# A change to a kernel

A Trainium2 kernel in raw Bass. Each change is traced through the code before it is run; then its result is given, and at the end why.

## The inputs

The reference program's inputs, by name, type and shape:

~~~text
L0_attn_x: float32 [8, 512, 128]
L0_attn_W_qkv: float32 [3072, 128]
L0_attn_b_qkv: float32 [3072]
L0_attn_W_o: float32 [128, 1024]
L0_attn_b_o: float32 [128]
L0_ffn_gate_w: float32 [8, 128]
L0_ffn_w_up: float32 [8, 256, 128]
L0_ffn_w_down: float32 [8, 128, 256]
L0_ffn_expert_bias: float32 [8]
L1_attn_Wq: float32 [128, 128]
L1_attn_Wk: float32 [128, 128]
L1_attn_Wv: float32 [128, 128]
L1_ffn_w_gate: float32 [352, 128]
L1_ffn_w_up: float32 [352, 128]
L1_ffn_w_down: float32 [128, 352]
~~~

## The kernel

This version passes the check below. Parts that the changes do not touch are left out, as marked.

~~~python
from contextlib import ExitStack
import concourse.bass as bass
from concourse import mybir
ALU = mybir.AluOpType
ACT = mybir.ActivationFunctionType
AX = mybir.AxisListType.X
F32 = mybir.dt.float32
F32R = mybir.dt.float32r
BF16 = mybir.dt.bfloat16
I32 = mybir.dt.int32
P = 128
def macaron_kernel(nc, x_in, W_qkv, b_qkv, W_o, b_o, gate_w, w_up, w_down, expert_bias,
                   Wq, Wk, Wv, f_gate, f_up, f_down, out, stages=("moe0", "attn0", "moe1", "ffn0", "attn1", "ffn1")):
    NB, S, D = x_in.shape
    TPB = S // P
# ... lines 16 to 19 left out
    NPR = b_qkv.shape[0] // 3 // P
    DH = P // 2
    HD = NPR * P
    F = f_gate.shape[0]
# ... lines 24 to 29 left out
    assert D == P and S == 512
    ctx = ExitStack()
    with ctx:
        def sb(name, shape, dt=F32):
            return ctx.enter_context(nc.sbuf_tensor(name, shape, dt))
# ... lines 35 to 37 left out
            return ctx.enter_context(nc.semaphore(name))
        def sems(prefix, names):
            return {n: sem(f"{prefix}_{n}") for n in names.split()}
        bank = [psum(f"bank{i}", [P, 512]) for i in range(8)]
        x = sb("x_res", [P, NB * TPB, D])
        ident = sb("ident", [P, P])
        ident_bf = sb("ident_bf", [P, P], BF16)
        upT_hi = sb("upT_hi", [P, CH, P], F32R)
        upT_lo = sb("upT_lo", [P, CH, P], F32R)
        downT = sb("downT", [P, CH, D])
        gateT_hi = sb("gateT_hi", [P, NE], F32R)
        gateT_lo = sb("gateT_lo", [P, NE], F32R)
        ebias = sb("ebias", [P, NE])
        tri = sb("tri", [P, NE, NE])
        pick = sb("pick", [3 * NE, NE, P], BF16)
        minus_half = sb("minus_half", [P, TPB])
        minus_one = sb("minus_one", [P, TPB])
        magic = sb("magic", [P, 1])
        qkvT_hi = sb("qkvT_hi", [P, 3, HD], F32R)
        qkvT_lo = sb("qkvT_lo", [P, 3, HD], F32R)
        bqk = sb("bqk", [P, NPR, 3])
        bv = sb("bv", [P, HD])
        woT = sb("woT", [P, NPR, D])
        bo = sb("bo", [P, 1])
        fgT = sb("fgT", [P, F])
        fuT = sb("fuT", [P, F])
        fdT = sb("fdT", [P, FT, D])
        wqk1 = sb("wqk1", [P, 3, D])
        mask_kq = sb("mask_kq", [P, P], BF16)
        mask_qk = sb("mask_qk", [P, P], BF16)
        ROWS = [sum(S - kt * P for kt in range(k)) for k in range(TPB + 1)]
        arena = sb("arena", [P, 2 * TPB * HD + 4 * ROWS[TPB]])
        at = 0
        def carve(n):
            nonlocal at
            at += n
            return arena[:, at - n:at]
        stage = carve((2 * CH + 1 + 3 * NPR + NPR) * P).rearrange("p (t d) -> p t d", d=P)
        fstage = carve(3 * FT * P)
        fs_v, fs_e = carve(3 * FT * P), carve(3 * FT * P)
        at = 0
        v = [carve(TPB * HD).rearrange("p (t n) -> p t n", n=HD) for _ in range(2)]
        prob = [carve(2 * ROWS[TPB]).rearrange("p (h n) -> p h n", h=2) for _ in range(2)]
        at = 0
        f_x, f_xv, f_xe = carve(S), carve(S), carve(S)
        f_sg = [carve(F) for _ in range(2)]
        f_h = [carve(F) for _ in range(2)]
        f_v = [carve(F) for _ in range(2)]
        f_e = [carve(F) for _ in range(2)]
        f_q = [carve(FT * P) for _ in range(2)]
        f_xT = [carve(S), sb("f_xT1", [P, S])[:, :]]
        f_qT = [carve(FT * P).rearrange("p (c t) -> p c t", c=FT) for _ in range(2)]
        a_q = [carve(S) for _ in range(2)]
        a_k = [carve(S) for _ in range(2)]
        a_v = [carve(S).rearrange("p (t d) -> p t d", d=D) for _ in range(2)]
        a_p = [carve(S) for _ in range(2)]
        a_pT = [carve(S).rearrange("p (t d) -> p t d", d=D) for _ in range(2)]
        a_y = [carve(S) for _ in range(2)]
        NBK = 3 * FT * P // BLK
        bmax = [sb(f"bmax{i}", [P, NBK]) for i in range(2)]
        bscale = [sb(f"bscale{i}", [P, NBK]) for i in range(2)]
        bnudged = [sb(f"bnudged{i}", [P, NBK]) for i in range(2)]
        binv = [sb(f"binv{i}", [P, NBK]) for i in range(2)]
        xmax = sb("xmax", [P, S // BLK])
        xscale = sb("xscale", [P, S // BLK])
        xnudged = sb("xnudged", [P, S // BLK])
        xinv = sb("xinv", [P, S // BLK])
        a_max = [sb(f"a_max{i}", [P, 2]) for i in range(2)]
# ... lines 106 to 115 stand in the diff
        vscaled = [sb(f"vscaled{i}", [P, 2 * TPB, DH]) for i in range(2)]
        zT = [sb(f"zT{i}", [P, S]) for i in range(2)]
        mv = sb("mv", [P, TPB, 2])
        st6 = sb("st6", [P, TPB, 6])
        rstd = sb("rstd", [P, TPB])
        shift = sb("shift", [P, TPB])
        rstd_pow = sb("rstd_pow", [P, TPB])
        yn = sb("yn", [P, TPB, D])
        yT_hi = [sb(f"yT_hi{i}", [P, S], F32R) for i in range(2)]
        yT_lo = [sb(f"yT_lo{i}", [P, S], F32R) for i in range(2)]
        exp_l = sb("exp_l", [P, TPB, NE])
        den = sb("den", [P, TPB, NE])
        score = sb("score", [P, TPB, NE])
        biased = sb("biased", [P, TPB, NE])
        beats = sb("beats", [P, TPB, NE, NE])
        ties = sb("ties", [P, TPB, NE, NE])
        rank = sb("rank", [P, TPB, NE])
        wsel = sb("wsel", [P, TPB, NE])
        wrest = sb("wrest", [P, TPB, NE])
        w3 = sb("w3", [P, TPB, 3, NE], BF16)
        w3T = [sb(f"w3T{i}", [3 * NE, S], BF16) for i in range(2)]
        wb = [sb(f"wb{i}", [P, S]) for i in range(2)]
        tbuf = [sb(f"tbuf{i}", [P, S]) for i in range(3)]
        hbuf = [sb(f"hbuf{i}", [P, S]) for i in range(3)]
        oT = sb("oT", [P, S])
        load = sems("load", "x0 x up down gate bias qkv wo f w1")
        setup = sems("setup", "id_zero id consts tri pick mask tr hi lo pad fq bv bvc")
        done = sems("done", " ".join(stages))
        stored = sem("stored")
        passed = sem("passed")
        kinds = {
            "moe": "stat dch pch rstd yn yT hi lo logit expl pden srec pool redu rank w3 w3Tp w3T u t h d bc wb acc oT outT",
            "attn0": "dch stat pch rstd yn yT hi lo vp misc pq pk hiq hik loq lok s max exp inv vs z zc o oT outT",
            "ffn": "dch stat pch rstd yn yT xq xT g sg u hc0 hc1 hq hT hTc o acc pad",
            "attn1": "dch stat pch rstd yn yT yc pq qc pk kc pv vc s m max exp inv pt ptc o acc",
        }
        M = {}
        own = {}
        for name in stages:
            kind = name if name in kinds else name[:-1]
            if kind not in own:
                own[kind] = [sems(kind, kinds[kind]), 0]
            M[name] = own[kind][0] if name in kinds else tuple(own[kind])
            own[kind][1] += NPAIR
        def after(name):
            return done[stages[stages.index(name) - 1]]
        def alone(eng):
            eng.sem_inc(passed, 1)
        def weight_groups():
            flat_hi, flat_lo = (w[:, :, :].rearrange("p c n -> p (c n)") for w in (qkvT_hi, qkvT_lo))
            router = [([stage[0:NE, 2 * CH, :]], gateT_hi[:, :], gateT_lo[:, :], load["gate"], 16)]
            up = [([stage[:, 4 * g + k, :] for k in range(4)], upT_hi[:, 4 * g:4 * g + 4, :], upT_lo[:, 4 * g:4 * g + 4, :],
                   load["up"], 16) for g in range(CH // 4)]
            down = [([stage[:, CH + 4 * g + k, :] for k in range(4)], downT[:, 4 * g:4 * g + 4, :], None, load["down"], 16)
                    for g in range(CH // 4)]
            qkv = [([stage[:, Q0 + 4 * g + k, :] for k in range(4)], flat_hi[:, g * S:(g + 1) * S], flat_lo[:, g * S:(g + 1) * S],
                    load["qkv"], 48) for g in range(3 * NPR // 4)]
            wo = [([stage[:, O0 + 4 * g + k, :] for k in range(4)], woT[:, 4 * g:4 * g + 4, :], None, load["wo"], 16)
                  for g in range(NPR // 4)]
            fp4 = [([fstage[0:min(P, F - t * P), (w * FT + t) * P:(w * FT + t + 1) * P] for t in range(FT)], dst, None,
                    setup["fq"], QSTEPS) for w, dst in enumerate((fgT[:, :], fuT[:, :]))]
            fp4 += [([fstage[:, (2 * FT + t) * P:(2 * FT + t + 1) * P] for t in range(FT)], fdT[:, :, :], None,
                     setup["fq"], QSTEPS)]
            return router + up, down, qkv + wo, fp4
        QSTEPS = 10
        ACT_STEP = 6
        PARTS = [len(part) for part in ([0] * (1 + CH // 4), [0] * (CH // 4), [0] * NPR, [0] * 3)]
# ... lines 183 to 187 left out
        O0 = Q0 + 3 * NPR
        MAGIC = 1.5 * 2.0 ** 22
        def quant_steps(vec, pool, y, val, exp, q, mx, sc, nud, inv):
# ... lines 191 to 194 left out
            return [
# ... lines 196 to 201 left out
                lambda: nc.scalar.activation(exp, exp, ACT.Identity, scale=MAGIC / 2, bias=magic[:, :]),
                lambda: vec.tensor_tensor(val, val, exp, ALU.add),
                lambda: vec.tensor_tensor(val, val, exp, ALU.subtract),
                lambda: pool.tensor_tensor(qb, vb, over(sc), ALU.mult),
            ]
        def setup_sync(sp):
# ... lines 208 to 211 left out
            sp.dma_start(ebias[:, :], expert_bias.rearrange("(a e) -> a e", a=1).broadcast_to([P, NE])).then_inc(load["bias"], 16)
# ... lines 213 to 215 left out
            for c in range(3):
                sp.dma_start(stage[:, Q0 + c * NPR:Q0 + (c + 1) * NPR, :], wq[c]).then_inc(load["qkv"], 16)
            sp.dma_start(stage[:, O0:O0 + NPR, :].rearrange("p t d -> p (t d)"), W_o).then_inc(load["wo"], 16)
            sp.dma_start(x[:, TPB:, :], xt[:, TPB:, :]).then_inc(load["x"], 16)
            for w, src in enumerate((f_gate, f_up)):
                for t in range(FT):
                    rows = min(P, F - t * P)
                    sp.dma_start(fstage[0:rows, (w * FT + t) * P:(w * FT + t + 1) * P], src[t * P:t * P + rows, :])\
                      .then_inc(load["f"], 16)
            sp.dma_start(fstage[:, 2 * FT * P:2 * FT * P + F], f_down).then_inc(load["f"], 16)
            with nc.allow_non_contiguous_dma("a few hundred biases"):
                sp.dma_start(bqk[:, :, :], b_qkv.rearrange("(p r c) -> r p c", r=P, c=3)).then_inc(load["w1"], 16)
# ... lines 228 to 254 left out
        def weights_tensor(pe, part):
            for n, b, (tiles, hi, lo, ready, count) in numbered(part):
                pe.wait_ge(ready, count)
                back = 1 if part == 3 else 4
                if n >= back:
                    pe.wait_ge(setup["hi"], n - back + 1)
                    if part < 3:
                        pe.wait_ge(setup["lo"], n - back + 1)
                for k, tile in enumerate(tiles):
                    rows = tile.shape[0]
                    last = nc.tensor.transpose(b[:, k * P:k * P + rows], tile, ident[0:rows, 0:rows])
                last.then_inc(setup["tr"], 1)
        def weights_scalar(act, part):
            for n, b, (tiles, hi, lo, ready, count) in numbered(part):
                act.wait_ge(setup["tr"], n + 1)
                width = sum(t.shape[0] for t in tiles)
                nc.scalar.activation(hi, b[:, 0:width], ACT.Copy).then_inc(setup["hi"], 1)
        def weights_vector(dve, part):
            for n, b, (tiles, hi, lo, ready, count) in numbered(part):
                dve.wait_ge(setup["hi"], n + 1)
                width = sum(t.shape[0] for t in tiles)
                if lo is not None:
                    ins = nc.vector.tensor_tensor(lo, b[:, 0:width], hi.bitcast(F32), ALU.subtract)
                else:
                    ins = nc.vector.engine_nop()
                ins.then_inc(setup["lo"], 1)
# ... lines 281 to 305 left out
        def ln_norm(dve, s, T, n):
            dve.wait_ge(s["rstd"], T.of(1, n + 1))
            dve.wait_ge(s["yT"], T.of(1, n))
            for t in range(TPB):
                nc.vector.tensor_scalar(yn[:, t, :], x[:, T.tile(n, t), :], mv[:, t, 0:1], rstd[:, t:t + 1],
                                        ALU.subtract, ALU.mult).then_inc(s["yn"], 1)
        def ln_norm_scalar(act, s, T, n):
            act.wait_ge(s["rstd"], T.of(1, n + 1))
            act.wait_ge(s["yT"], T.of(1, n))
            for t in range(TPB):
                nc.scalar.activation(yn[:, t, :], x[:, T.tile(n, t), :], ACT.Identity, scale=rstd[:, t:t + 1],
                                     bias=shift[:, t:t + 1]).then_inc(s["yn"], 1)
        def ln_rstd(pool, s, T, n, rms=False, shifted=False):
# ... lines 319 to 329 left out
            link(nc.gpsimd.tensor_scalar(rstd_pow[:, :], mv[:, :, 1], LN_EPS, None, ALU.add))
# ... lines 331 to 341 left out
            link(nc.gpsimd.tensor_scalar(rstd_pow[:, :], rstd_pow[:, :], RMS_EPS, None, ALU.add))
# ... lines 343 to 345 left out
        class Turn:
            def __init__(self, i, batches=2, base=0):
                self.i, self.batches, self.base = i, batches, base
            def at(self, per, k):
                return self.i * per + (self.base * per + k)
            def of(self, per, n, k=0):
                return self.at(per * self.batches, per * n + k)
            def tile(self, n, t=0):
                return self.i * (self.batches * TPB) + (n * TPB + t)
# ... lines 355 to 358 left out
        def moe_vector(dve, name):
            s, base = M[name]
            LINKS = 8
            def prep_lo(T, n):
                dve.wait_ge(s["hi"], T.at(2, n + 1))
                nc.vector.tensor_tensor(yT_lo[n % 2][:, :], bank[7][:, :], yT_hi[n % 2][:, :].bitcast(F32),
                                        ALU.subtract).then_inc(s["lo"], 1)
# ... lines 366 to 369 left out
            def prep_rank(T, n):
# ... lines 371 to 380 left out
                nc.vector.tensor_tensor(beats[:, :, :, :], beats[:, :, :, :], ties[:, :, :, :], ALU.add).then_inc(s["dch"], 1)
                dve.wait_ge(s["dch"], T.at(2 * LINKS, base + 4))
                dve.wait_ge(s["rank"], T.at(2, n))
                nc.vector.tensor_reduce(rank[:, :, :], beats[:, :, :, :], AX, ALU.add).then_inc(s["redu"], 1)
# ... lines 385 to 390 left out
            def add_out(T, n):
                dve.wait_ge(s["outT"], T.at(2, n + 1))
                xs = x[:, bass.ds(T.tile(n), TPB), :]
                last = nc.vector.tensor_tensor(xs, xs, bank[6][:, :].rearrange("p (t d) -> p t d", d=D), ALU.add)
# ... lines 395 to 437 left out
        def moe_gpsimd(pool, name):
            s, base = M[name]
            STEPS = 6
            def prep(T, n):
# ... lines 442 to 451 left out
                nc.gpsimd.tensor_scalar(den[:, :, :], exp_l[:, :, :], 1.0, None, ALU.add).then_inc(s["pden"], 1)
# ... lines 453 to 455 left out
                nc.gpsimd.tensor_tensor(biased[:, :, :], score[:, :, :], eb, ALU.add).then_inc(s["pool"], 1)
# ... lines 457 to 463 left out
                link(nc.gpsimd.tensor_tensor(wrest[:, :, :], wsel[:, :, :], w3[:, :, 0, :], ALU.subtract))
                alone(pool)
                link(nc.gpsimd.tensor_copy(w3[:, :, 1, :], wrest[:, :, :]))
                link(nc.gpsimd.tensor_tensor(wsel[:, :, :], wrest[:, :, :], w3[:, :, 1, :], ALU.subtract))
# ... lines 468 to 474 left out
            if name == stages[0]:
                pool.wait_ge(setup["consts"], 2)
                pool.wait_ge(load["bias"], 16)
# ... lines 478 to 481 left out
        def moe_scalar(act, name):
            s, base = M[name]
            def prep_hi(T, n):
                act.wait_ge(s["yT"], T.at(2, n + 1))
                act.wait_ge(s["u"], T.at(G, max(0, (n - 1) * CH)))
                nc.scalar.activation(yT_hi[n % 2][:, :], bank[7][:, :], ACT.Copy).then_inc(s["hi"], 1)
# ... lines 488 to 491 left out
            def prep_w3T(T, n):
                act.wait_ge(s["w3Tp"], T.at(2, n + 1))
                act.wait_ge(s["bc"], T.at(2 * NE, max(0, (n - 1) * NE)))
                nc.scalar.activation(w3T[n % 2][:, :], bank[7][0:3 * NE, 0:S // 2].bitcast(BF16), ACT.Copy).then_inc(s["w3T"], 1)
            def bcast(T, e):
                act.wait_ge(s["bc"], T.at(2 * NE, e + 1))
                act.wait_ge(s["t"], T.at(G, max(0, CPE * (e - 1))))
                nc.scalar.activation(wb[e % 2][:, :], bank[5][:, :], ACT.Copy).then_inc(s["wb"], 1)
# ... lines 500 to 503 left out
            def evac(T, n):
                act.wait_ge(s["d"], T.at(G, (n + 1) * CH))
                act.wait_ge(s["outT"], T.at(2, n))
                nc.scalar.activation(oT[:, :], bank[3 + n][:, :], ACT.Copy, scale=0.5).then_inc(s["oT"], 1)
# ... lines 508 to 537 left out
        def moe_tensor(pe, name):
# ... lines 539 to 545 left out
            def prep_logits(T, n):
                pe.wait_ge(s["lo"], T.at(2, n + 1))
                for t in range(TPB):
                    o = bank[7][:, t * NE:(t + 1) * NE]
                    ts = slice(t * P, (t + 1) * P)
# ... lines 551 to 554 left out
            def prep_w3(T, n):
                pe.wait_ge(s["rank"], T.at(2, n + 1))
                pe.wait_ge(s["expl"], T.at(2, n + 1))
                dst = bank[7][0:3 * NE, 0:S // 2].bitcast(BF16)
# ... lines 559 to 568 left out
            def up(T, g):
                n, c = g // CH, g % CH
                if c == 0:
                    pe.wait_ge(s["lo"], T.at(2, n + 1))
                pe.wait_ge(s["t"], T.at(G, max(0, g - 2)))
                o = bank[g % 3][:, :]
                nc.tensor.matmul(o, upT_hi[:, c, :], yT_hi[n][:, :], start=True, stop=False)
                nc.tensor.matmul(o, upT_hi[:, c, :], yT_lo[n][:, :], start=False, stop=False)
                nc.tensor.matmul(o, upT_lo[:, c, :], yT_hi[n][:, :], start=False, stop=True).then_inc(s["u"], 1)
            def down(T, g):
                n, c = g // CH, g % CH
                pe.wait_ge(s["h"], T.at(G, g + 1))
                if c == 0:
                    pe.wait_ge(s["oT"], T.at(2, 0))
                nc.tensor.matmul(bank[3 + n][:, :], downT[:, c, :], hbuf[g % 3][:, :], start=c == 0, stop=c == CH - 1)\
                    .then_inc(s["d"], 1)
            def out_transpose(T, n):
                pe.wait_ge(s["oT"], T.at(2, n + 1))
                pe.wait_ge(s["acc"], T.at(2, n))
                for t in range(TPB):
                    last = nc.tensor.transpose(bank[6][:, t * P:(t + 1) * P], oT[:, t * P:(t + 1) * P], ident[:, :])
                last.then_inc(s["outT"], 1)
            def body(T, last):
                bcast(T, 0)
                for g in range(G):
                    for n, o in ((1, 0), (2, CH)):
                        if n == 2 and last:
                            continue
                        if g == o + 4:
                            prep_transpose(T, n)
                        if g == o + 7:
                            prep_logits(T, n)
                        if g == o + 12:
                            prep_w3(T, n)
                    up(T, g)
                    if g % CPE == CPE - 1 and g + 1 < G:
                        bcast(T, (g + 1) // CPE)
                    if g >= 2:
                        down(T, g - 2)
                    if g == CH + 3:
                        out_transpose(T, 0)
                    if name == stages[0] and last and g == G - 4:
                        weights_tensor(pe, 3)
                down(T, G - 2)
                down(T, G - 1)
                out_transpose(T, 1)
            if name == stages[0]:
                pe.wait_ge(setup["id"], 2)
            else:
                pe.wait_ge(after(name), 1)
            for part, step in enumerate((prep_transpose, prep_logits, prep_w3)):
                if name == stages[0]:
                    weights_tensor(pe, part)
                step(Turn(0, 2, base), 0)
            if name == stages[0]:
                pe.wait_ge(setup["lo"], sum(PARTS[:3]))
                pe.wait_ge(setup["pick"], 3)
            turns(pe, body, base)
        def steps(eng, batches, body, base=0):
            n = NB // batches
            body(Turn(0, batches, base), True, False)
            with eng.Fori(1, n - 1) as i:
                body(Turn(i, batches, base), False, False)
            body(Turn(n - 1, batches, base), False, True)
        def active(jj, count, first, last):
            return (jj >= 0 or not first) and jj < count
        def before(k, first):
            return max(0, k) if first else k
        G0 = 2 * NPR
# ... lines 638 to 643 stand in the diff
            def transposes(T, n, use):
                pe.wait_ge(s["yn"], T.of(TPB, n + 1))
                pe.wait_ge(s["misc"], use)
                for t in range(TPB):
                    last = nc.tensor.transpose(bank[7][:, t * P:(t + 1) * P], yn[:, t, :], ident[:, :])
                last.then_inc(s["yT"], 1)
            def v_group(T, n, j, use):
                t, half = j % TPB, j // TPB
                if j == 0:
                    pe.wait_ge(s["lo"], T.of(1, n + 1))
                pe.wait_ge(s["misc"], use)
                ts, hs = slice(t * P, (t + 1) * P), slice(half * S, (half + 1) * S)
                yh, yl = yT_hi[n % 2][:, ts], yT_lo[n % 2][:, ts]
                nc.tensor.matmul(bank[7][:, :], yh, qkvT_hi[:, 2, hs], start=True, stop=False)
                nc.tensor.matmul(bank[7][:, :], yh, qkvT_lo[:, 2, hs], start=False, stop=False)
                nc.tensor.matmul(bank[7][:, :], yl, qkvT_hi[:, 2, hs], start=False, stop=True).then_inc(s["vp"], 1)
            def project(T, g, c):
# ... lines 661 to 667 stand in the diff
                nc.tensor.matmul(o, qkvT_hi[:, c, ws], yT_lo[n % 2][:, :], start=False, stop=False)
                nc.tensor.matmul(o, qkvT_lo[:, c, ws], yT_hi[n % 2][:, :], start=False, stop=True)\
                    .then_inc(s["pk" if c else "pq"], 1)
# ... lines 671 to 686 stand in the diff
                if kt == 0:
                    pe.wait_ge(s["vs"], T.at(G0, g + 1))
                    pe.wait_ge(s["zc"], T.at(G0, g))
                for h in range(2):
                    last = nc.tensor.matmul(bank[5][h * DH:(h + 1) * DH, kt * P:S], vscaled[g % 2][:, 2 * kt + h, :],
                                            prob[g % 2][:, h, ROWS[kt]:ROWS[kt + 1]], start=kt == 0, stop=kt == TPB - 1)
                if kt == TPB - 1:
                    last.then_inc(s["z"], 1)
            def output(T, g):
                p = g % NPR
                pe.wait_ge(s["zc"], T.at(G0, g + 1))
                if p == 0:
                    pe.wait_ge(s["oT"], T.at(2, g // NPR))
                nc.tensor.matmul(bank[6][:, :], woT[:, p, :], zT[g % 2][:, :], start=p == 0, stop=p == NPR - 1)\
                    .then_inc(s["o"], 1)
            def out_transpose(T, n, use, split):
                pe.wait_ge(s["oT"], T.at(2, n + 1))
                pe.wait_ge(s["misc"], use)
                pe.wait_ge(s["lo"], T.at(2, split))
                for t in range(TPB):
                    last = nc.tensor.transpose(bank[7][:, t * P:(t + 1) * P], oT[:, t * P:(t + 1) * P], ident[:, :])
                last.then_inc(s["outT"], 1)
            def body(T, first, last_turn):
                use = 1 if first else 0
                def misc(k=1):
                    nonlocal use
                    use += k
                    return T.at(MISC, VG - 1 + use - k)
                for g in range(G0):
                    for m in range(T0):
                        scores(T, g, m, first)
                        if m == 1 and g == 2 and not first:
                            out_transpose(T, -1, misc(), 2)
                        if m == 1 and g == 1:
                            transposes(T, 1, misc(0))
                        if m == 1 and g == NPR + 1 and not last_turn:
                            transposes(T, 2, misc(0))
                        if m == 1 and g == NPR + 2:
                            out_transpose(T, 0, misc(), 2 if last_turn else 3)
                        if m == 0 and (g + 1 < G0 or not last_turn):
                            project(T, g + 1, 0)
                        if m == 2 and (g >= 2 or not first):
                            output(T, g - 2)
                        if m == 2 and (g + 1 < G0 or not last_turn):
                            project(T, g + 1, 1)
                        if m in (3, 6) and 3 <= g < 3 + VG // 2:
                            v_group(T, 1, 2 * (g - 3) + m // 6, misc())
                        if m in (3, 6) and NPR + 3 <= g < NPR + 3 + VG // 2 and not last_turn:
                            v_group(T, 2, 2 * (g - NPR - 3) + m // 6, misc())
                        if m >= T0 - TPB and (g >= 1 or not first):
                            attend(T, g - 1, m - (T0 - TPB))
                if last_turn:
                    output(T, G0 - 2)
                    for kt in range(TPB):
                        attend(T, G0 - 1, kt)
                    output(T, G0 - 1)
                    out_transpose(T, 1, misc(), 2)
                assert use == MISC + 1 - VG if last_turn else use == MISC
            pe.wait_ge(after("attn0"), 1)
            pe.wait_ge(load["w1"], 16 * 5)
            for p in range(NPR):
                last = nc.tensor.matmul(bank[p // 4][:, p % 4 * P:(p % 4 + 1) * P], bqk[:, p, 2:3].broadcast_to([P, P]),
                                        ident[:, :], start=p % 4 == 0, stop=p % 4 == 3, skip_group_check=True)
            last.then_inc(setup["bv"], 1)
            pe.wait_ge(setup["mask"], 2)
            pe.wait_ge(setup["bvc"], NPR // 4)
            transposes(Turn(0), 0, 0)
            for j in range(VG):
                v_group(Turn(0), 0, j, j)
            project(Turn(0), 0, 0)
            project(Turn(0), 0, 1)
            steps(pe, 2, body)
        def attn0_vector(dve):
            s = M["attn0"]
            def split_y(T, n):
                dve.wait_ge(s["hi"], T.of(1, n + 1))
                nc.vector.tensor_tensor(yT_lo[n % 2][:, :], bank[7][:, :], yT_hi[n % 2][:, :].bitcast(F32), ALU.subtract)\
                    .then_inc(s["lo"], 1)
            def v_bias(T, n, j):
                t, half = j % TPB, j // TPB
                dve.wait_ge(s["vp"], T.of(VG, n, j + 1))
                if j == 0:
# ... lines 769 to 780 stand in the diff
                nc.vector.tensor_reduce(nmax[g % 2][:, m:m + 1], bank[c % 3][:, 0:S - m // 2 * P], AX, ALU.max, negate=True)\
                    .then_inc(s["max"], 1)
            def inverse(T, g):
                dve.wait_ge(s["exp"], T.at(T0 * G0, T0 * (g + 1)))
                nc.vector.reciprocal(rinv[g % 2][:, :], sums[g % 2][:, :]).then_inc(s["inv"], 1)
            def add_out(T, n):
                dve.wait_ge(s["outT"], T.at(2, n + 1))
                xs = x[:, bass.ds(T.tile(n), TPB), :]
                nc.vector.tensor_tensor(xs, xs, bank[7][:, :].rearrange("p (t d) -> p t d", d=D), ALU.add)\
                    .then_inc(s["misc"], 1)
            def body(T, first, last_turn):
                for g in range(G0):
                    for m in range(T0):
                        tile_max(T, g, m)
                        if m == 1:
                            if g >= 1 or not first:
                                inverse(T, g - 1)
                            if g == 0:
                                ln_stats(dve, s, T, 1, A_LINKS)
                            if g == NPR and not last_turn:
                                ln_stats(dve, s, T, 2, A_LINKS)
                        if m == 5 and g == 0:
                            ln_norm(dve, s, T, 1)
                        if m == 5 and g == NPR and not last_turn:
                            ln_norm(dve, s, T, 2)
                        if m == 3 and g == 1:
                            split_y(T, 1)
                        if m == 3 and g == NPR + 1 and not last_turn:
                            split_y(T, 2)
                        if m == 3 and g == NPR + 2:
# ... lines 811 to 820 stand in the diff
                            v_bias(T, 2, 2 * (g - NPR - 3) + m // 7)
                if last_turn:
                    inverse(T, G0 - 1)
                    add_out(T, 1)
            dve.wait_ge(after("attn0"), 1)
            ln_stats(dve, s, Turn(0), 0, A_LINKS)
            ln_norm(dve, s, Turn(0), 0)
            dve.wait_ge(setup["bv"], 1)
            for h in range(NPR // 4):
                nc.vector.tensor_copy(bv[:, h * S:(h + 1) * S], bank[h][:, :]).then_inc(setup["bvc"], 1)
            dve.wait_ge(setup["bvc"], NPR // 4)
# ... lines 832 to 839 stand in the diff
        def attn0_scalar(act):
            s = M["attn0"]
            def round_y(T, n):
# ... lines 843 to 853 stand in the diff
                if m == 0:
                    act.wait_ge(s["z"], T.at(G0, before(g - 1, first)))
                nc.scalar.activation(prob[g % 2][:, h, ROWS[kt]:ROWS[kt + 1]], bank[c % 3][:, 0:S - kt * P], ACT.Exp,
                                     bias=nmax[g % 2][:, m:m + 1], accum_out=sums[g % 2][:, m:m + 1]).then_inc(s["exp"], 1)
            def copy_z(T, g, first):
                act.wait_ge(s["z"], T.at(G0, g + 1))
                act.wait_ge(s["o"], T.at(G0, before(g - 1, first)))
                nc.scalar.activation(zT[g % 2][:, :], bank[5][:, :], ACT.Copy).then_inc(s["zc"], 1)
            def evac(T, n):
                act.wait_ge(s["o"], T.at(G0, (n + 1) * NPR))
                act.wait_ge(s["outT"], T.at(2, n))
                nc.scalar.activation(oT[:, :], bank[6][:, :], ACT.Identity, bias=bo[:, :]).then_inc(s["oT"], 1)
            def body(T, first, last_turn):
                for g in range(G0):
                    for m in range(T0):
                        exponent(T, g, m, first)
                        if m == 0 and (g >= 2 or not first):
                            copy_z(T, g - 2, first)
                        if m == 2 and g == 1:
# ... lines 873 to 882 stand in the diff
                            evac(T, -1)
                if last_turn:
                    copy_z(T, G0 - 2, first)
                    copy_z(T, G0 - 1, first)
# ... lines 887 to 894 stand in the diff
            def scale_v(T, g, first):
                pool.wait_ge(s["inv"], T.at(G0, g + 1))
                if g % NPR == 0:
                    pool.wait_ge(s["misc"], T.at(MISC, 2 * VG if g else VG if first else VG - 1))
                vp = v[g // NPR][:, :, g % NPR * P:(g % NPR + 1) * P].rearrange("p t (h d) -> p t h d", d=DH)
                ri = rinv[g % 2][:, :].rearrange("p (t h a) -> p t h a", h=2, a=1).broadcast_to([P, TPB, 2, DH])
                nc.gpsimd.tensor_tensor(vscaled[g % 2][:, :, :].rearrange("p (t h) d -> p t h d", h=2), vp, ri, ALU.mult)\
                    .then_inc(s["vs"], 1)
            def body(T, first, last_turn):
                for g in range(G0):
                    if g == 0:
                        ln_rstd(pool, s, T, 1, rms=True)
                    if g == NPR - 1 and not last_turn:
                        scale_v(T, g, first)
                        ln_rstd(pool, s, T, 2, rms=True)
                        continue
                    scale_v(T, g, first)
            pool.wait_ge(after("attn0"), 1)
            ln_rstd(pool, s, Turn(0), 0, rms=True)
            steps(pool, 2, body)
        F_LINKS = TPB
        JF = 2 * TPB
        LAG = 3
        CHAIN = QSTEPS
        POOL_STEPS = (5, 10)
        def chain_at(T, j, k):
            return T.at(CHAIN * JF // 2, j // 2 * CHAIN + k)
        def h_steps(j):
            b = j % 2
            product = lambda: nc.vector.tensor_tensor(f_h[b], bank[2 + b][:, 0:F], f_sg[b], ALU.mult)
            return [product] + quant_steps(nc.vector, nc.gpsimd, f_h[b], f_v[b], f_e[b], f_q[b][:, 0:F],
                                           bmax[b], bscale[b], bnudged[b], binv[b])
        def x_steps():
            y = yn[:, :, :].rearrange("p t d -> p (t d)")
            return quant_steps(nc.vector, nc.gpsimd, y, f_xv, f_xe, f_x, xmax, xscale, xnudged, xinv)
        def ffn_vector(dve, name):
            s, base = M[name]
            def x_step(T, n, k):
                if k:
                    dve.wait_ge(s["xq"], T.of(QSTEPS, n, k))
                else:
                    dve.wait_ge(s["yn"], T.of(TPB, n + 1))
                x_steps()[k]().then_inc(s["xq"], 1)
            def h_step(T, j, k, first):
                if k:
                    dve.wait_ge(s[f"hc{j % 2}"], chain_at(T, j, k))
                if k == 2 and (j >= 2 or not first):
                    dve.wait_ge(s["hq"], T.at(JF, j - 1))
                h_steps(j)[k]().then_inc(s[f"hc{j % 2}"], 1)
            def add_out(T, j):
                dve.wait_ge(s["o"], T.at(JF, j + 1))
                xs = x[:, T.tile(0, j), :]
                nc.vector.scalar_tensor_tensor(xs, bank[5 + j % 2][:, 0:D], 0.5, xs, ALU.mult, ALU.add).then_inc(s["acc"], 1)
            def body(T, first, last):
                for j in range(JF + LAG + 1 if last else JF):
                    n, t = j // TPB + 1, j % TPB
                    follows = j < JF and not (last and n == 2)
                    if not last and t == TPB - 2:
                        ln_stats(dve, s, T, n + 1, F_LINKS)
                    if j < JF:
                        dve.wait_ge(s["sg"], T.at(JF, j + 1))
                        dve.wait_ge(s["u"], T.at(JF, j + 1))
                        if active(j - 2, JF, first, last):
                            dve.wait_ge(s[f"hc{j % 2}"], chain_at(T, j - 2, CHAIN))
                        h_step(T, j, 0, first)
                    if active(j - 1, JF, first, last):
                        h_step(T, j - 1, 6, first)
# ... lines 962 to 1025 left out
        def ffn_scalar(act, name):
            s, base = M[name]
            def copy_x(T, n):
                act.wait_ge(s["yT"], T.of(1, n + 1))
                act.wait_ge(s["u"], T.at(JF, max(0, (n - 1) * TPB)))
                nc.scalar.activation(f_xT[n % 2], bank[7][:, :], ACT.Copy).then_inc(s["xT"], 1)
# ... lines 1032 to 1042 left out
            def copy_h(T, j, first):
# ... lines 1044 to 1046 left out
                nc.scalar.activation(f_qT[j % 2], bank[4][:, 0:FT * P].rearrange("p (c t) -> p c t", c=FT), ACT.Copy)\
# ... lines 1048 to 1120 left out
        def attn1_tensor(pe):
# ... lines 1122 to 1128 left out
            def project(T, n, c):
                pe.wait_ge(s["yc"], T.of(1, n + 1))
                pe.wait_ge(s["kc" if c else "qc"], T.of(1, n))
                nc.tensor.matmul(bank[5 + c][:, :], wqk1[:, c, :], a_y[n % 2], start=True, stop=True)\
                    .then_inc(s["pk" if c else "pq"], 1)
# ... lines 1134 to 1151 left out
            def transpose_p(T, j, first):
# ... lines 1153 to 1155 left out
                for kt in range(j % TPB + 1):
                    last = nc.tensor.transpose(bank[2 + j % 2][:, kt * P:(kt + 1) * P], a_p[j % 2][:, kt * P:(kt + 1) * P],
                                               ident[:, :])
                last.then_inc(s["pt"], 1)
            def attend(T, j, first):
# ... lines 1161 to 1166 left out
                for kt in range(qt + 1):
                    last = nc.tensor.matmul(bank[4][:, 0:D], a_pT[j % 2][:, kt, :], a_v[n % 2][:, kt, :], start=kt == 0, stop=kt == qt)
# ... lines 1169 to 1192 left out
        def attn1_vector(dve):
            s = M["attn1"]
            def copy_k(T, n):
                dve.wait_ge(s["pk"], T.of(1, n + 1))
# ... lines 1197 to 1209 left out
            def add_out(T, j):
# ... lines 1211 to 1213 left out
                nc.vector.scalar_tensor_tensor(xs, bank[4][:, 0:D], a_inv[j % 4][:, :], xs, ALU.mult, ALU.add).then_inc(s["acc"], 1)
# ... lines 1215 to 1242 left out
        def attn1_scalar(act):
            s = M["attn1"]
            def copy_y(T, n):
                act.wait_ge(s["yT"], T.of(1, n + 1))
                nc.scalar.activation(a_y[n % 2], bank[7][:, :], ACT.Copy).then_inc(s["yc"], 1)
            def copy_q(T, n):
                act.wait_ge(s["pq"], T.of(1, n + 1))
                nc.scalar.activation(a_q[n % 2], bank[5][:, :], ACT.Copy).then_inc(s["qc"], 1)
            def exponent(T, j, first):
# ... lines 1252 to 1257 left out
                nc.scalar.activation(a_p[b][:, 0:w], bank[b][:, 0:w], ACT.Exp, scale=SCALE, bias=a_max[b][:, 1:2],
                                     accum_out=a_sum[b][:, :]).then_inc(s["exp"], 1)
            def copy_p(T, j, first):
# ... lines 1261 to 1264 left out
                nc.scalar.activation(a_pT[j % 2][:, 0:w, :], bank[2 + j % 2][:, 0:w * P].rearrange("p (t d) -> p t d", d=P),
                                     ACT.Copy).then_inc(s["ptc"], 1)
            def body(T, first, last):
                for j in range(J1 + 2 if last else J1):
                    n, qt = j // TPB + 1, j % TPB
                    if j < J1:
                        exponent(T, j, first)
                        if not (last and n == 2):
                            if qt == 1:
                                copy_y(T, n)
                            if qt == 2:
                                copy_q(T, n)
# ... lines 1277 to 1280 left out
            copy_q(Turn(0), 0)
# ... lines 1282 to 1368 left out
~~~

## The check

Each version is built for the chip and then run in the instruction-level simulator with its race detector on. The run must end, and the outputs must be finite and agree with the reference within bounds. A version can fail by a data race, a semaphore race, a deadlock, NaN or inf, wrong values, a read of memory that it has not written, or a refusal by the build. The simulator fills memory that was never written with NaN and refuses most reads of bytes that still belong to an earlier tile.

## Change 1, to the kernel above

~~~diff
--- before.py
+++ after.py
@@ -106,10 +106,9 @@
         a_sum = [sb(f"a_sum{i}", [P, 1]) for i in range(2)]
         a_inv = [sb(f"a_inv{i}", [P, 1]) for i in range(4)]
         r_ln = sb("r_ln", [P, TPB])
-        q_hi = [sb(f"q_hi{i}", [P, S], F32R) for i in range(2)]
+        q_twice = [sb(f"q_twice{i}", [P, 2, S], F32R) for i in range(2)]
+        k_parts = [sb(f"k_parts{i}", [P, 2, S], F32R) for i in range(2)]
         q_lo = [sb(f"q_lo{i}", [P, S], F32R) for i in range(2)]
-        k_hi = [sb(f"k_hi{i}", [P, S], F32R) for i in range(2)]
-        k_lo = [sb(f"k_lo{i}", [P, S], F32R) for i in range(2)]
         nmax = [sb(f"nmax{i}", [P, 2 * TPB]) for i in range(2)]
         sums = [sb(f"sums{i}", [P, 2 * TPB]) for i in range(2)]
         rinv = [sb(f"rinv{i}", [P, 2 * TPB]) for i in range(2)]
@@ -638,6 +637,10 @@
         T0 = 2 * TPB
         VG = 2 * TPB
         A_LINKS = TPB
+        HALF = [slice(0, DH), slice(DH, P)]
+        QN, KN = 3, 2
+        ACT_Q, ACT_K = (1, 2, 3), (4, 5)
+        DVE_Q, DVE_K = (2, 3, 4), (5, 6)
         MISC = 2 * (1 + VG)
         def attn0_tensor(pe):
             s = M["attn0"]
@@ -661,7 +664,11 @@
                 n, p = g // NPR, g % NPR
                 if p == 0 and c == 0:
                     pe.wait_ge(s["lo"], T.of(1, n + 1))
-                pe.wait_ge(s["lok" if c else "loq"], T.at(G0, g))
+                if c:
+                    pe.wait_ge(s["lok"], T.at(KN * G0, KN * g))
+                else:
+                    pe.wait_ge(s["loq"], T.at(QN * G0, QN * g))
+                    pe.wait_ge(s["hiq"], T.at(QN * G0, QN * g))
                 ws = slice(p * P, (p + 1) * P)
                 o = bank[3 + c][:, :]
                 nc.tensor.matmul(o, qkvT_hi[:, c, ws], yT_hi[n % 2][:, :], start=True, stop=False)
@@ -671,16 +678,15 @@
             def scores(T, g, m, first):
                 kt, h = m // 2, m % 2
                 if m == 0:
-                    pe.wait_ge(s["loq"], T.at(G0, g + 1))
-                    pe.wait_ge(s["lok"], T.at(G0, g + 1))
+                    pe.wait_ge(s["hiq"], T.at(QN * G0, QN * (g + 1)))
+                    pe.wait_ge(s["loq"], T.at(QN * G0, QN * (g + 1)))
+                    pe.wait_ge(s["lok"], T.at(KN * G0, KN * (g + 1)))
                 c = T0 * g + m
                 pe.wait_ge(s["exp"], T.at(T0 * G0, before(max(c - 2, min(c, 1) - 1), first)))
-                rows, ks, qs = slice(h * DH, (h + 1) * DH), slice(kt * P, (kt + 1) * P), slice(kt * P, S)
+                ks, qs = slice(kt * P, (kt + 1) * P), slice(kt * P, S)
                 o = bank[c % 3][:, 0:S - kt * P]
-                kh, kl, qh, ql = (t[g % 2][rows, u] for t, u in ((k_hi, ks), (k_lo, ks), (q_hi, qs), (q_lo, qs)))
-                nc.tensor.matmul(o, kh, qh, start=True, stop=False)
-                nc.tensor.matmul(o, kh, ql, start=False, stop=False)
-                nc.tensor.matmul(o, kl, qh, start=False, stop=False)
+                nc.tensor.matmul(o, k_parts[g % 2][:, h, ks], q_twice[g % 2][:, h, qs], start=True, stop=False)
+                nc.tensor.matmul(o, k_parts[g % 2][HALF[h], h, ks], q_lo[g % 2][HALF[h], qs], start=False, stop=False)
                 nc.tensor.matmul(o[:, 0:P], ident_bf[:, :], mask_kq[:, :], start=False, stop=True).then_inc(s["s"], 1)
             def attend(T, g, kt):
                 pe.wait_ge(s["exp"], T.at(T0 * G0, T0 * g + 2 * kt + 2))
@@ -769,12 +775,21 @@
                     dve.wait_ge(s["vs"], T.at(G0, max(0, (n - 1) * NPR)))
                 nc.vector.tensor_tensor(v[n % 2][:, t, half * S:(half + 1) * S], bank[7][:, :],
                                         bv[:, half * S:(half + 1) * S], ALU.add).then_inc(s["misc"], 1)
-            def split(T, g, c):
-                dve.wait_ge(s["hik" if c else "hiq"], T.at(G0, g + 1))
-                hi, lo = (k_hi, k_lo) if c else (q_hi, q_lo)
-                nc.vector.scalar_tensor_tensor(lo[g % 2][:, :], bank[3 + c][:, :], bqk[:, g % NPR, c:c + 1],
-                                               hi[g % 2][:, :].bitcast(F32), ALU.add, ALU.subtract)\
-                    .then_inc(s["lok" if c else "loq"], 1)
+            def rest_q(T, g, h):
+                hs = HALF[h]
+                dve.wait_ge(s["hiq"], T.at(QN * G0, QN * g + h + 1))
+                nc.vector.scalar_tensor_tensor(q_lo[g % 2][hs, :], bank[3][hs, :], bqk[hs, g % NPR, 0:1],
+                                               q_twice[g % 2][hs, h, :].bitcast(F32), ALU.add, ALU.subtract)\
+                    .then_inc(s["loq"], 1)
+            def copy_q(T, g):
+                dve.wait_ge(s["hiq"], T.at(QN * G0, QN * g + 2))
+                nc.vector.tensor_copy(q_twice[g % 2][HALF[0], 1, :], q_twice[g % 2][HALF[1], 1, :]).then_inc(s["loq"], 1)
+            def rest_k(T, g, h):
+                hs = HALF[h]
+                dve.wait_ge(s["hik"], T.at(KN * G0, KN * g + h + 1))
+                nc.vector.scalar_tensor_tensor(k_parts[g % 2][HALF[1 - h], h, :], bank[4][hs, :], bqk[hs, g % NPR, 1:2],
+                                               k_parts[g % 2][hs, h, :].bitcast(F32), ALU.add, ALU.subtract)\
+                    .then_inc(s["lok"], 1)
             def tile_max(T, g, m):
                 c = T0 * g + m
                 dve.wait_ge(s["s"], T.at(T0 * G0, c + 1))
@@ -811,10 +826,13 @@
                             add_out(T, 0)
                         if m == 3 and g == 2 and not first:
                             add_out(T, -1)
-                        if m == 3 and (g + 1 < G0 or not last_turn):
-                            split(T, g + 1, 0)
-                        if m == 5 and (g + 1 < G0 or not last_turn):
-                            split(T, g + 1, 1)
+                        if g + 1 < G0 or not last_turn:
+                            if m in DVE_Q[0:2]:
+                                rest_q(T, g + 1, DVE_Q.index(m))
+                            if m == DVE_Q[2]:
+                                copy_q(T, g + 1)
+                            if m in DVE_K:
+                                rest_k(T, g + 1, DVE_K.index(m))
                         if m in (4, 7) and 3 <= g < 3 + VG // 2:
                             v_bias(T, 1, 2 * (g - 3) + m // 7)
                         if m in (4, 7) and NPR + 3 <= g < NPR + 3 + VG // 2 and not last_turn:
@@ -832,8 +850,11 @@
             split_y(Turn(0), 0)
             for j in range(VG):
                 v_bias(Turn(0), 0, j)
-            split(Turn(0), 0, 0)
-            split(Turn(0), 0, 1)
+            rest_q(Turn(0), 0, 0)
+            rest_q(Turn(0), 0, 1)
+            copy_q(Turn(0), 0)
+            rest_k(Turn(0), 0, 0)
+            rest_k(Turn(0), 0, 1)
             steps(dve, 2, body)
             dve.wait_ge(s["misc"], NB * (1 + VG))
             nc.vector.engine_nop().then_inc(done["attn0"], 1)
@@ -843,11 +864,18 @@
                 act.wait_ge(s["yT"], T.of(1, n + 1))
                 act.wait_ge(s["pk"], T.at(G0, max(0, (n - 1) * NPR)))
                 nc.scalar.activation(yT_hi[n % 2][:, :], bank[7][:, :], ACT.Copy).then_inc(s["hi"], 1)
-            def rounded(T, g, c):
-                act.wait_ge(s["pk" if c else "pq"], T.at(G0, g + 1))
-                hi = k_hi if c else q_hi
-                nc.scalar.activation(hi[g % 2][:, :], bank[3 + c][:, :], ACT.Identity, bias=bqk[:, g % NPR, c:c + 1])\
-                    .then_inc(s["hik" if c else "hiq"], 1)
+            def round_q(T, g, h):
+                act.wait_ge(s["pq"], T.at(G0, g + 1))
+                nc.scalar.activation(q_twice[g % 2][HALF[h], h, :], bank[3][HALF[h], :], ACT.Identity,
+                                     bias=bqk[HALF[h], g % NPR, 0:1]).then_inc(s["hiq"], 1)
+            def copy_q(T, g):
+                act.wait_ge(s["hiq"], T.at(QN * G0, QN * g + 1))
+                nc.scalar.activation(q_twice[g % 2][HALF[1], 0, :], q_twice[g % 2][HALF[0], 0, :], ACT.Copy)\
+                    .then_inc(s["hiq"], 1)
+            def round_k(T, g, h):
+                act.wait_ge(s["pk"], T.at(G0, g + 1))
+                nc.scalar.activation(k_parts[g % 2][HALF[h], h, :], bank[4][HALF[h], :], ACT.Identity,
+                                     bias=bqk[HALF[h], g % NPR, 1:2]).then_inc(s["hik"], 1)
             def exponent(T, g, m, first):
                 c, kt, h = T0 * g + m, m // 2, m % 2
                 act.wait_ge(s["max"], T.at(T0 * G0, c + 1))
@@ -873,10 +901,13 @@
                             round_y(T, 1)
                         if m == 2 and g == NPR + 1 and not last_turn:
                             round_y(T, 2)
-                        if m == 1 and (g + 1 < G0 or not last_turn):
-                            rounded(T, g + 1, 0)
-                        if m == 3 and (g + 1 < G0 or not last_turn):
-                            rounded(T, g + 1, 1)
+                        if g + 1 < G0 or not last_turn:
+                            if m in ACT_Q[0:2]:
+                                round_q(T, g + 1, ACT_Q.index(m))
+                            if m == ACT_Q[2]:
+                                copy_q(T, g + 1)
+                            if m in ACT_K:
+                                round_k(T, g + 1, ACT_K.index(m))
                         if m == 5 and g == NPR + 1:
                             evac(T, 0)
                         if m == 5 and g == 1 and not first:
@@ -887,8 +918,11 @@
                     evac(T, 1)
             act.wait_ge(after("attn0"), 1)
             round_y(Turn(0), 0)
-            rounded(Turn(0), 0, 0)
-            rounded(Turn(0), 0, 1)
+            round_q(Turn(0), 0, 0)
+            round_q(Turn(0), 0, 1)
+            copy_q(Turn(0), 0)
+            round_k(Turn(0), 0, 0)
+            round_k(Turn(0), 0, 1)
             steps(act, 2, body)
         def attn0_gpsimd(pool):
             s = M["attn0"]
~~~

### Trace

1. Inventory.
- Allocation: `q_hi`, `k_hi`, `k_lo` go. `q_twice` and `k_parts`, each [P, 2, S] F32R in two slots, arrive, and `q_lo` stays.
- Constants: `HALF`, `QN, KN = 3, 2`, `ACT_Q`, `ACT_K`, `DVE_Q`, `DVE_K`.
- `project` (banks 3 and 4): waits are rescaled, with an added `hiq` wait.
- `scores`: waits on `hiq`, `loq`, `lok`. Three product matmuls become two, in banks `c % 3`.
- Vector: `split` becomes `rest_q`, `copy_q`, `rest_k`. Loop places are m = 2,3,4 and 5,6, and the prologue changes too.
- Scalar: `rounded` becomes `round_q`, `copy_q`, `round_k`, at m = 1,2,3 and 4,5, and in the prologue.

2. Does the algebra hold? For h=0, `k_parts[:, 0, ks]` has hi of head 0 in rows 0..63 (`round_k`, `HALF[h], h`) and lo of head 0 in rows 64..127 (`rest_k`, `HALF[1 - h], h`). `q_twice[:, 0, qs]` has q hi in 0..63 and its copy in 64..127 (scalar `copy_q`). The K=128 contraction gives kh·qh + kl·qh. The second matmul uses `k_parts[HALF[0], 0, ks]` = kh with `q_lo[HALF[0]]`.
For h=1, hi lies in 64..127, and lo and the Vector copy lie in 0..63. The second matmul takes rows 64..127 of both operands. These are the three old products, so the values agree.

3. Is every byte written before its first read? `q_twice` has four pieces: [0..63,0] by round_q(0), [64..127,1] by round_q(1), [64..127,0] by the scalar copy, [0..63,1] by the Vector copy. `k_parts` has two from `round_k` and two from `rest_k`. `q_lo` has both halves from `rest_q`. The prologues issue all of these for group 0, so nothing is left NaN.

4. Counts. Per group `hiq` rises 3 (all on Scalar), `loq` 3 (all on Vector), `hik` 2 and `lok` 2. Group 0: `scores` waits for hiq 3, loq 3, lok 2. Middle group 5: 18, 18, 12. With G0 = 2·NPR groups in a turn, `T.at(QN * G0, QN * g)` for turn i is 3·G0·i + 3g. In the last iteration of a non-last turn g+1 = G0, which gives 3·G0·(i+1), the next turn's group 0. On the last turn `g + 1 < G0` removes that work on all three engines. Each semaphore has one incrementing engine, so no wait can be met by a rival increment.

5. Do local waits cover their producers? Scalar `copy_q` waits hiq ≥ 3g+1, and the first increment is round_q(0), its source. That real semaphore wait covers the same-engine read after write. Vector `rest_q(h)` waits 3g+h+1, hence round_q(h). Vector `copy_q` waits 3g+2 and reads [64..127,1], written by round_q(1). `rest_k(h)` waits 2g+h+1. All agree.

6. Could `scores` read k hi without order, as it never waits on `hik`? It waits `lok` ≥ 2(g+1), whose last increment is on rest_k(1), which waited hik ≥ 2g+2. The chain covers both hi pieces.

7. Reuse of a slot: round_q for group 2 overwrites slot 0, used by scores of group 0. It waits `pq` ≥ 3, which comes from project(2,0), issued at g=1, m=0, after all group 0 scores. Matmuls complete in program order (the Trainium skill, TensorE page), so those reads are over. Earlier Vector and Scalar readers are covered as project(2,0) waits loq ≥ 6 and hiq ≥ 6. Vector's cross-half write follows round_q(1) of group 2. For k, project(2,1) waits lok ≥ 4 and `round_k` waits pk ≥ 3. Each reuse is ordered.

8. Projection banks: project(g+1,0) overwrites bank 3 after both full counts for group g, so both readers are finished. For bank 4, lok ≥ 2(g+1) implies the Scalar reads through `hik`.

9. Does splitting make a bank collision? Scalar round_q(1) may read bank 3 partitions 64..127 while Vector rest_q(0) reads 0..63. Formerly the whole Scalar read ended first, so this overlap is new. The PSUM page of the Trainium skill makes the conflict unit bank × 32-partition quadrant, and measures different quadrants of one bank as clean. Quadrants 2,3 against 0,1 are disjoint. rest_q(1) starts only after round_q(1), and Scalar's later copy touches SBUF only. Bank 4 has the same pattern: round_k(1) beside rest_k(0), disjoint quadrants. No byte is shared either.

10. Parallel SBUF accesses: scalar `copy_q` reads [0..63,0] while rest_q(0) reads it, which is read with read. Its write [64..127,0] is touched by no Vector instruction. The Vector copy's write [0..63,1] is not touched by Scalar. rest_k(0) writes [64..127,0] while round_k(1) writes [64..127,1]: different free range.

11. Deadlock, iteration g. PE: scores(g,0), then project(g+1,0), whose counts were reached in iteration g-1 (Scalar m=3, Vector m=4). Scalar m=1: exponent, then round_q(0) on `pq`. Vector m=2: tile_max, then rest_q(0), needing Scalar's m=1, which needs tile_max at m=1 only. Vector m=3 needs Scalar m=2, and Vector m=4 needs Scalar m=2 as well. `pk` is issued at PE m=2, Scalar takes it at 4 and 5, Vector at 5 and 6. Each Vector piece is one m behind its Scalar piece, and Scalar at m needs Vector only up to tile_max(m). scores(g+1,0) follows all of these.
Neighbours: v_bias at m=4 and 7 depends on PE m=3 and 6, whose `exp` waits reach back two tiles, and those exponents need nothing from v_bias. split_y at m=3 needs round_y at Scalar m=2. No cycle appears.

12. Operand rules. In `rest_k`, PSUM input, SBUF input and pointer scalar all start at partition 0 or all at 64, and only the output starts elsewhere. The hang pattern of the VectorE page needs two SBUF tensor inputs in differing quadrants, which is absent here. The copies have one input each, 64 partitions at start 0 or 64. `round_q`, `round_k`, `rest_q` and `rest_k` only read PSUM. The Trainium skill does not say that an output may not start at another quadrant, and its hold model treats output quadrants separately from inputs. F32R outputs are produced as F32R, and copying rounded values keeps them rounded. The copies read F32R without `bitcast`; nothing printed shows this to be refused.

13. Matmul groups: the first has start=True over [P, width], K=128. The second has K=64 at row 0 or 64, and the mask matmul K=128 has stop=True. Width is at most 512 fp32, one bank. The K=64 and K=128 pieces overlap in row groups, so they are not disjoint row tiles running side by side. One group is open in the bank, and the `exp` wait guards reuse.

14. Space: per slot 8 KiB becomes 4+4+2 = 10 KiB, so growth is 4 KiB per partition in total. The sizes from left-out lines prevent a full total, so no overflow is shown.

15. Weighing: no fault is established. The riskiest new accesses are the concurrent half-bank reads of banks 3 and 4, closed by `bank[3][HALF[h], :]` and `bank[4][hs, :]` lying in disjoint quadrants, and the cross-half writes, closed for `scores` by `pe.wait_ge(s["hiq"], T.at(QN * G0, QN * (g + 1)))` and its two companions. Remaining doubt rests on space and on builder acceptance of the shifted F32R copies. The forecast is a pass.

Verdict before the run: it passes the check (chance of passing: 84 in 100).

### Result

The version passed the check.

## Why change 1 passed

A near version failed with a data race:

~~~text
PsumBankConflict: PSUM bank conflict (core 0): DVE READ(bank3) and the earlier Activation READ(bank3) both use PSUM bank 3, partitions 0-31, and nothing orders them: the earlier instruction is Activation instruction #249 and engine DVE is only synchronized with Activation instructions through #247.
Prior Instruction I-1947 : ACT Activation wait:S[attn0_pq]>=1 out=[dt.float32r@q_twice0_set+65536:[[1024, 64], [1, 512]]] in=[dt.float32@bank3_set:[[512, 64], [1, 512]], dt.float32@bqk_set:[[24, 64], [1, 1]], 1, 0] func=ActivationFunctionType.Identity  update:S[attn0_hiq]++1
[cut]
~~~

From that version to this one:

~~~diff
--- before.py
+++ after.py
@@ -865,8 +865,12 @@
                 act.wait_ge(s["pk"], T.at(G0, max(0, (n - 1) * NPR)))
                 nc.scalar.activation(yT_hi[n % 2][:, :], bank[7][:, :], ACT.Copy).then_inc(s["hi"], 1)
-            def round_q(T, g, h, to):
+            def round_q(T, g, h):
                 act.wait_ge(s["pq"], T.at(G0, g + 1))
-                nc.scalar.activation(q_twice[g % 2][HALF[to], h, :], bank[3][HALF[h], :], ACT.Identity,
+                nc.scalar.activation(q_twice[g % 2][HALF[h], h, :], bank[3][HALF[h], :], ACT.Identity,
                                      bias=bqk[HALF[h], g % NPR, 0:1]).then_inc(s["hiq"], 1)
+            def copy_q(T, g):
+                act.wait_ge(s["hiq"], T.at(QN * G0, QN * g + 1))
+                nc.scalar.activation(q_twice[g % 2][HALF[1], 0, :], q_twice[g % 2][HALF[0], 0, :], ACT.Copy)\
+                    .then_inc(s["hiq"], 1)
             def round_k(T, g, h):
                 act.wait_ge(s["pk"], T.at(G0, g + 1))
@@ -900,7 +904,7 @@
                         if g + 1 < G0 or not last_turn:
                             if m in ACT_Q[0:2]:
-                                round_q(T, g + 1, ACT_Q.index(m), ACT_Q.index(m))
+                                round_q(T, g + 1, ACT_Q.index(m))
                             if m == ACT_Q[2]:
-                                round_q(T, g + 1, 0, 1)
+                                copy_q(T, g + 1)
                             if m in ACT_K:
                                 round_k(T, g + 1, ACT_K.index(m))
@@ -915,7 +919,7 @@
             act.wait_ge(after("attn0"), 1)
             round_y(Turn(0), 0)
-            round_q(Turn(0), 0, 0, 0)
-            round_q(Turn(0), 0, 1, 1)
-            round_q(Turn(0), 0, 0, 1)
+            round_q(Turn(0), 0, 0)
+            round_q(Turn(0), 0, 1)
+            copy_q(Turn(0), 0)
             round_k(Turn(0), 0, 0)
             round_k(Turn(0), 0, 1)
~~~

Change 1 lets Vector start on bank 3 before Scalar has finished with it. `rest_q` for h=0 waits for `QN * g + h + 1`, the first of three `hiq` increments, then reads `bank[3][hs, :]`, partitions 0..63. The only Scalar read that may still run is `round_q` for h=1, on partitions 64..127. The third Scalar step, `copy_q`, takes its source from `q_twice[g % 2][HALF[0], 0, :]`, so it needs no PSUM.

The near version made that copy with `round_q(Turn(0), 0, 0, 1)`, a second read of bank 3 partitions 0..63. The message prints it: 64 partitions of `bank3_set` in, and out at `q_twice0_set+65536`, which at 1024 elements per partition is partition 64, half 0. It waits for `S[attn0_pq]>=1`, so it belongs to group 0. It is #249, while Vector is synchronized only through #247, the first `round_q`. The Vector reader is likely `rest_q` for h=0; its instruction is cut.

The deciding rule is in the message and in the Trainium skill's PSUM page: two engines on one bank and quadrant conflict, reads against reads included. The page measured such reads as colliding on trn2, and different quadrants of one bank as clean. The passing version itself is not run on a chip.

The new `copy_q` reads what an earlier Scalar instruction wrote; `act.wait_ge(s["hiq"], T.at(QN * G0, QN * g + 1))` orders that.

The trace in hindsight. The forecast was right. Step 9 decided it: disjoint quadrants, and "Scalar's later copy touches SBUF only", the point on which the near version failed.

Step 11 has false words. "Each Vector piece is one m behind its Scalar piece": `copy_q` on Vector stands at m=4 and waits for `round_q` at m=2, two behind. "which needs tile_max at m=1 only": `round_q` also waits for `pq`. "reach back two tiles": a count of c-2 ends with tile c-3, three back. "those exponents need nothing from v_bias": the exponent at m=0 waits for `z`, which stands behind `vs` and so behind `v_bias` pieces of earlier groups, though not behind the piece in question. None of these makes a cycle.

The pass settles the doubts of steps 12, 14 and 15 for the build: the space and the shifted F32R copies were accepted.

To carry over. When one PSUM read is split into halves and the other engine is released after the first half, check every later instruction of the first engine for a second read of the released bank and quadrants, reads against reads included.
